# A change to a kernel

A Trainium2 kernel in raw Bass. Each change is traced through the code before it is run; then its result is given, and at the end why.

## The inputs

The reference program's inputs, by name, type and shape:

~~~text
L0_attn_x: float32 [2, 1024, 128]
L0_attn_Wq: float32 [128, 128]
L0_attn_bq: float32 [128]
L0_attn_Wk: float32 [128, 128]
L0_attn_bk: float32 [128]
L0_attn_Wv: float32 [128, 128]
L0_attn_bv: float32 [128]
L0_ffn_router_w: float32 [8, 128]
L0_ffn_w1: float32 [8, 128, 512]
L0_ffn_b1: float32 [8, 512]
L0_ffn_w2: float32 [8, 512, 128]
L0_ffn_b2: float32 [8, 128]
L0_c: float32 [2, 128]
L0_wmod: float32 [128, 768]
L1_attn_Wq: float32 [128, 1024]
L1_attn_Wk: float32 [128, 1024]
L1_attn_Wv: float32 [128, 1024]
L1_attn_Wo: float32 [1024, 128]
L1_attn_rel_emb: float32 [32, 16]
L1_ffn_wi: float32 [512, 128]
L1_ffn_bi: float32 [512]
L1_ffn_wo: float32 [128, 512]
L1_ffn_bo: float32 [128]
L1_ffn_lora_A: float32 [8, 16, 128]
L1_ffn_lora_B: float32 [8, 512, 16]
L1_ffn_gate_w: float32 [8, 128]
L1_ffn_gate_b: float32 [8]
L1_c: float32 [2, 128]
L1_wmod: float32 [128, 768]
~~~

## The kernel

This version passes the check below. Parts that the changes do not touch are left out, as marked.

~~~python
from contextlib import ExitStack
import numpy as np
import concourse.bass as bass
from concourse import mybir
F32 = mybir.dt.float32
F32R = mybir.dt.float32r
BF16 = mybir.dt.bfloat16
U32 = mybir.dt.uint32
ALU = mybir.AluOpType
ACT = mybir.ActivationFunctionType
AX = mybir.AxisListType
P = 128
B, S, D = 2, 1024, 128
TB = S // P
NT = B * TB
E = 8
F = 512
FC = F // P
N = B * S
CAP = -(-3 * N // (2 * E))
CT = CAP // P
H, DK = 16, 64
PAIRS = H // 2
R = 16
BUCKETS = 32
EPS = 1e-5
QK_SCALE = float(D) ** -0.5
NEG = -3.0e38
VEC = 2048
STRIP = S + (TB - 1) * P
CK = 512
STEPS = 4 * TB
UNIT = 2 * TB
ROWS = 64
def rel_one_hot():
    hot = np.zeros((BUCKETS, VEC), np.float32)
    for col in range(VEC - 1):
        rel = col - (S - 1)
        n = abs(rel)
        if n < 8:
            bucket = n
        else:
            bucket = min(8 + (n * n // 64).bit_length() - 1, 15)
        hot[bucket + (16 if rel > 0 else 0), col] = 1.0
    return hot
def build(nc, rel_hot, L0_attn_x, L0_attn_Wq, L0_attn_bq, L0_attn_Wk, L0_attn_bk, L0_attn_Wv, L0_attn_bv,
          L0_ffn_router_w, L0_ffn_w1, L0_ffn_b1, L0_ffn_w2, L0_ffn_b2, L0_c, L0_wmod,
          L1_attn_Wq, L1_attn_Wk, L1_attn_Wv, L1_attn_Wo, L1_attn_rel_emb,
          L1_ffn_wi, L1_ffn_bi, L1_ffn_wo, L1_ffn_bo, L1_ffn_lora_A, L1_ffn_lora_B,
          L1_ffn_gate_w, L1_ffn_gate_b, L1_c, L1_wmod, out):
    with ExitStack() as ctx:
        ctx.enter_context(nc.allow_non_contiguous_dma(reason="small weight rearrangements"))
        def sb(name, shape, dt=F32):
            return ctx.enter_context(nc.sbuf_tensor(name, shape, dt))
        def ps(name, cols):
            return ctx.enter_context(nc.psum_tensor(name, [P, cols], F32))
        def sem(name):
            return ctx.enter_context(nc.semaphore(name))
        slots_in = nc.dram_tensor("slots_in", (E * CAP + N, D), F32, kind="Internal").ap()
        slots_out = nc.dram_tensor("slots_out", (E * CAP, D), F32, kind="Internal").ap()
        x_saved = nc.dram_tensor("x_saved", (N, D), F32, kind="Internal").ap().rearrange("(t p) d -> p t d", p=P)
        bias_vec = nc.dram_tensor("bias_vec", (H, VEC), F32, kind="Internal")
        with nc.sbuf_tensor("x", [P, NT, D], F32) as x:
            pass
        h_high = sb("h_high", [P, N], F32R)
        with nc.sbuf_tensor("arena", [P, PAIRS * N], F32) as arena:
            pass
# ... lines 68 to 71 left out
        ident = sb("ident", [P, P])
        mod = sb("mod", [P, 2, B, 4, D])
        modc = sb("modc", [P, 2, 4, B])
        bst = sb("bst", [P, NT, 6])
# ... lines 76 to 78 left out
        probsT = sb("probsT", [P, 2, 2, TB, P])
        QS = sb("QS", [P, 2, 2, S], F32R)
        KS = sb("KS", [P, 2, 2, 2, S], F32R)
# ... lines 82 to 93 left out
        ctxT = arena[:, :].rearrange("p (a n) -> p a n", a=PAIRS)
        def part(region, at, n):
            return region[:, at:at + n]
        w1 = part(arena, 0, E * F).rearrange("p (e f) -> p e f", e=E)
        w2 = part(arena, 4096, E * F).rearrange("p (e c d) -> p e c d", e=E, c=FC)
        slotT = part(arena, 8192, E * CAP)
        slot_rows = part(arena, 11264, E * CAP).rearrange("p (t d) -> p t d", t=E * CT)
        wmod = [part(arena, 14336, 768), part(arena, 15104, 768)]
        siluT = part(arena, 15872, 4)
        before = part(arena, 15876, 64).bitcast(BF16)
# ... lines 104 to 144 left out
        SC = [ps("SC0", 2 * 512), ps("SC1", 2 * 512)]
        PT = [ps("PTA", 512), ps("PTB", 512)]
        CX = ps("CX", 512)
        MI = ps("MI", 512)
        CX0 = [CX[:, 0:P], MI[:, 0:P]]
        four = [PT[0][:, :], PT[1][:, :], CX[:, :], MI[:, :]]
        four_sc = [SC[0][:, 0:512], SC[0][:, 512:1024], SC[1][:, 0:512], SC[1][:, 512:1024]]
        sems = {}
        def ev(name):
            if name not in sems:
                sems[name] = ctx.enter_context(nc.semaphore("s_" + name))
            return sems[name]
        C_B1, C_BQ, C_BK, C_BI, C_C, C_RW, C_GW, NROWS = 0, 32, 33, 34, 38, 42, 50, 58
        WI, LA, WO, LB = 0, 4, 5, 9
        def bc_rows(ap, n):
            return ap.unsqueeze(2).to_broadcast([ap.shape[0], ap.shape[1], n])
        def bc_tiles(ap, n):
            return ap.unsqueeze(1).to_broadcast([ap.shape[0], n, ap.shape[1]])
        def tiles(b):
            return slice(b * TB, (b + 1) * TB)
        fills0 = [(kind, b, half) for b in range(B) for kind in "qkv" for half in range(2)]
        def out_of(f):
            mine = [g for g in range(f + 1) if (fills0[g][0] == "v") == (fills0[f][0] == "v")]
            return ("v0_out" if fills0[f][0] == "v" else "qk0_out"), len(mine)
        def load_strips(sp, copy, p):
            sp.dma_start(strips[:, copy, :, :],
                         bass.AP(bias_vec, p * (2 * VEC), [[1, P], [VEC, 2], [1, STRIP]])).then_inc(ev("strips%d" % copy), 16)
        def load_weights(sp, p):
            for n, w in enumerate((L1_attn_Wq, L1_attn_Wk, L1_attn_Wv)):
                sp.dma_start(wpair[:, n, :], w[:, bass.ts(p, P)]).then_inc(ev("ld_pair"), 16)
        def stack_half(sp, u, half):
            b, n = (u % 2, u) if isinstance(u, int) else (u[1], 2 * u[0] + u[1])
            for k in range(2):
                sp.wait_ge(ev("low_out"), 4 * n + 2 * half + k + 1)
                at = slice(half * 512, half * 512 + 512)
                for hd in range(2):
                    mine = slice(hd * DK, hd * DK + DK)
                    for side in range(2):
                        rows_ = slice(side * DK, side * DK + DK)
                        if k == 0:
                            sp.dma_start(QS[rows_, b, hd, at].bitcast(F32),
                                         stage_of(u, half)[mine, side, :].bitcast(F32)).then_inc(ev("stacked_q"), 16)
                        else:
                            sp.dma_start(KS[rows_, b, hd, :, at].bitcast(F32),
                                         stage_of(u, half)[mine, 2:4, :].bitcast(F32)).then_inc(ev("stacked_k"), 16)
        def pair_dma(sp, p, last=False):
            sp.wait_ge(ev("scores"), STEPS * p)
            for half in range(2):
                stack_half(sp, (p, 1), half)
            if last:
                return
            sp.wait_ge(ev("proj_full"), 12 * p + 12)
            load_weights(sp, p + 1)
            sp.wait_ge(ev("nmax_done"), STEPS * p + UNIT)
            load_strips(sp, 0, p + 1)
            for half in range(2):
# ... lines 201 to 204 left out
        def chunk_bank(u, c):
            return four[c % 4] if isinstance(u, int) else MI[:, :]
        def stage_of(u, q):
            return stage1 if isinstance(u, int) and q == 1 else stage[:, :, :]
        def has_chunk(i, last):
            return i < STEPS and i % 2 == 0 and i % UNIT < 12 and not (last and i >= UNIT)
        def act_chunk(act, u, c):
            b, n = (u % 2, u) if isinstance(u, int) else (u[1], 2 * u[0] + u[1])
            kind, q = chunks[c]
            act.wait_ge(ev("proj_full"), 6 * n + c + 1)
            if kind == "v":
                act.copy(V1[:, b, 4 * q:4 * q + 4, :].rearrange("p t d -> p (t d)"), chunk_bank(u, c)).then_inc(ev("high_out"), 1)
                return
            k = 0 if kind == "q" else 2
            if not isinstance(u, int):
                act.wait_ge(ev("stacked_" + kind), 64 * (2 * n + q))
            act.mul(stage_of(u, q)[:, k, :], chunk_bank(u, c), -1.0 if kind == "q" else 1.0).then_inc(ev("high_out"), 1)
        def act_step(act, p, i, first=False, last=False):
            n = STEPS * p + i
            G = STEPS // 2
            if i % 2 == 0 and not (first and i < 4) and i < STEPS + 4:
                g = i // 2 - 2
                act.wait_ge(ev("r_full"), G * p + g + 1)
                if not (first and g < 2):
                    act.wait_ge(ev("ctx_out"), G * p + g - 1)
                act.copy(Rsb[:, g % 2, :], MI[:, 0:P]).then_inc(ev("r_out"), 1)
            if not (first and i < 2) and i < STEPS + 2:
                j = (i - 2) % STEPS
                act.wait_ge(ev("ptA_full"), n - 1)
                if not (first and i < 6):
                    act.wait_ge(ev("pv_done"), G * p + (i - 2) // 2 - 1)
                act.copy(probsT[:, (j // 2) % 2, j % 2, 0:4, :].rearrange("p k q -> p (k q)"),
                         PT[0][:, :]).then_inc(ev("ptA_out"), 1)
            if i < STEPS:
                act.wait_ge(ev("nmax_done"), n + 1)
                if not (first and i < 2):
                    act.wait_ge(ev("ptB_full"), n - 1)
                act.activation(probs[:, i % 2, :], SC[i % 2][:, :], ACT.Exp, bias=nmax[:, i % 4:i % 4 + 1],
                               scale=-1.0, accum_out=rsum[:, i % 4:i % 4 + 1]).then_inc(ev("exp_done"), 1)
            if has_chunk(i, last):
                act_chunk(act, (p + i // UNIT, (i // UNIT + 1) % 2), i % UNIT // 2)
        def pair_act(act, p, first=False, last=False):
            for i in range(STEPS):
                act_step(act, p, i, first, last)
        def dve_chunk(dve, u, c):
            n = u if isinstance(u, int) else 2 * u[0] + u[1]
            kind, q = chunks[c]
            if kind == "v":
                return
            k = 0 if kind == "q" else 2
            dve.wait_ge(ev("high_out"), 6 * n + c + 1)
            dve.scalar_tensor_tensor(out=stage_of(u, q)[:, k + 1, :], in0=chunk_bank(u, c), scalar=-1.0 if kind == "q" else 1.0,
                                     in1=stage_of(u, q)[:, k, :].bitcast(F32), op0=ALU.mult, op1=ALU.subtract).then_inc(ev("low_out"), 1)
        def dve_step(dve, p, i, first=False, last=False):
            n = STEPS * p + i
            if i % 2 == 0 and not (first and i < 6):
# ... lines 261 to 263 left out
                gg = g % (STEPS // 2)
                pair = p if g >= 0 else p - 1
                dve.tensor_tensor(arena[:, bass.ds(pair * N + gg * P, P)],
                                  bass.AP(CX, P - 1, [[512, P], [-1, P]]),
                                  bass.AP(Rsb, (g % 2) * P + P - 1, [[2 * P, P], [-1, P]]), ALU.mult).then_inc(ev("ctx_out"), 1)
            if i < STEPS:
                b, qt, hd = i // UNIT, (i % UNIT) // 2, i % 2
                dve.wait_ge(ev("scores"), n + 1)
                if i % UNIT == 0:
                    dve.wait_ge(ev("strips%d" % b), 16 * (p + 1) if isinstance(p, int) else p * 16 + 16)
                at = (TB - 1 - qt) * P
                dve.sem_inc(ev("minimum_started"), 1)
                dve.tensor_tensor_reduce(SC[hd][:, :], SC[hd][:, :], strips[:, b, hd, at:at + S], 1.0, 3.4e38,
                                         ALU.add, ALU.min, nmax[:, i % 4:i % 4 + 1]).then_inc(ev("nmax_done"), 1)
            if not (first and i < 2) and i < STEPS + 2:
                j = (i - 2) % STEPS
                dve.wait_ge(ev("ptB_full"), n - 1)
                if not (first and i < 6):
                    dve.wait_ge(ev("pv_done"), STEPS // 2 * p + (i - 2) // 2 - 1)
                dve.tensor_copy(probsT[:, (j // 2) % 2, j % 2, 4:8, :].rearrange("p k q -> p (k q)"),
                                PT[1][:, :]).then_inc(ev("ptB_out"), 1)
            if has_chunk(i, last):
                dve_chunk(dve, (p + i // UNIT, (i // UNIT + 1) % 2), i % UNIT // 2)
            if i % 2 == 0 and not (first and i < 2) and i < STEPS + 2:
                j = (i - 2) % 4
                dve.wait_ge(ev("exp_done"), n)
                if not (first and i < 6):
                    dve.wait_ge(ev("r_full"), STEPS // 2 * p + i // 2 - 2)
                dve.reciprocal(rinv[:, j:j + 2], rsum[:, j:j + 2]).then_inc(ev("rinv_small"), 1)
                dve.wait_ge(ev("rinv_small"), STEPS // 2 * p + i // 2)
                dve.tensor_copy(rwide[:, j // 2, :, :], rinv[:, j:j + 2].unsqueeze(2).to_broadcast([P, 2, DK])).then_inc(ev("rinv_done"), 1)
        def pair_dve(dve, p, first=False, last=False):
            for i in range(STEPS):
                dve_step(dve, p, i, first, last)
        def pe_chunk(pe, u, c):
            b, n = (u % 2, u) if isinstance(u, int) else (u[1], 2 * u[0] + u[1])
            kind, q = chunks[c]
            if c == 0 and b == 0:
                pe.wait_ge(ev("w_split"), (u[0] if not isinstance(u, int) else 0) + 1)
            bank = chunk_bank(u, c)
            if isinstance(u, int):
                if c >= 4:
                    pe.wait_ge(ev("low_out"), c - 3)
            elif c >= 1 and chunks[c - 1][0] != "v":
                pe.wait_ge(ev("low_out"), 4 * n + c)
            else:
                pe.wait_ge(ev("high_out"), 6 * n + c)
            at = b * S + q * CK
            if kind == "v":
                for t in range(4):
                    ins = pe.matmul(bank[:, t * P:(t + 1) * P], hT[:, at + t * P:at + (t + 1) * P], wpair[:, 2, :],
                                    start=True, stop=True)
            else:
                for n, (hp, wp) in enumerate(((0, 0), (1, 0), (0, 1))):
                    rhs = h_parts[hp][:, at:at + CK]
                    if kind == "q":
                        rhs = bass.AP(h_parts[hp], at + P - 1, [[N, P], [P, CK // P], [-1, P]])
                    ins = pe.matmul(bank, wsplit[:, wp, "qk".index(kind), :], rhs, start=(n == 0), stop=(n == 2))
            ins.then_inc(ev("proj_full"), 1)
        def pe_step(pe, p, i, first=False, last=False):
            n = STEPS * p + i
            G = STEPS // 2
            if i < STEPS:
                b, qt, hd = i // UNIT, (i % UNIT) // 2, i % 2
                if i % UNIT == 0:
                    pe.wait_ge(ev("stacked_q"), p * 256 + 128 * (b + 1))
                    pe.wait_ge(ev("stacked_k"), p * 256 + 128 * (b + 1))
                if not (first and i < 2):
                    pe.wait_ge(ev("exp_done"), n - 1)
                lhs = QS[:, b, hd, qt * P:(qt + 1) * P]
                for k in range(2):
                    for part_ in range(2):
                        ins = pe.matmul(SC[hd][:, k * 512:(k + 1) * 512], lhs, KS[:, b, hd, part_, k * 512:(k + 1) * 512],
                                        start=(part_ == 0), stop=(part_ == 1))
                ins.then_inc(ev("scores"), 1)
            if not (first and i < 2) and i < STEPS + 2:
                j = (i - 2) % STEPS
                pe.wait_ge(ev("exp_done"), n - 1)
                for half in range(2):
                    if not (first and i < 3):
                        pe.wait_ge(ev("ptA_out" if half == 0 else "ptB_out"), n - 2)
                    for t in range(4):
                        ins = pe.transpose(PT[half][:, t * P:(t + 1) * P],
                                           probs[:, j % 2, (4 * half + t) * P:(4 * half + t + 1) * P], ident[:, :])
                    ins.then_inc(ev("ptA_full" if half == 0 else "ptB_full"), 1)
            if has_chunk(i, last):
                if not (first and i < 4):
                    pe.wait_ge(ev("r_out"), G * p + i // 2 - 1)
                pe_chunk(pe, (p + i // UNIT, (i // UNIT + 1) % 2), i % UNIT // 2)
            if not (first and i < 4):
                g, half = i // 2 - 2, i % 2
                gg = g % G
                vb = gg // TB
                pe.wait_ge(ev("ptA_out" if half == 0 else "ptB_out"), STEPS * p + 2 * g + 2)
                if half == 0 and not (first and g < 1):
                    pe.wait_ge(ev("ctx_out"), G * p + g)
# ... lines 360 to 366 left out
            if i % 2 == 1 and not (first and i < 3) and i < STEPS + 3:
# ... lines 368 to 377 left out
                pe.transpose(MI[:, 0:P], rwide[:, g % 2, :, :].rearrange("p h d -> p (h d)"),
                             ident[:, :]).then_inc(ev("r_full"), 1)
        def pair_pe(pe, p, first=False, last=False):
            for i in range(STEPS):
                pe_step(pe, p, i, first, last)
        block = ctx.enter_context(nc.Block())
        @block.sync
        def _(sp):
# ... lines 386 to 390 left out
            sp.dma_start(rows[C_C + 2:C_C + 4, :], L1_c).then_inc(ev("ld_rows"), 16)
            sp.dma_start(rows[C_RW:C_RW + E, :], L0_ffn_router_w).then_inc(ev("ld_rows"), 16)
            sp.dma_start(rows[C_GW:C_GW + E, :], L1_ffn_gate_w).then_inc(ev("ld_rows"), 16)
            for b in range(B):
# ... lines 395 to 405 left out
            sp.wait_ge(ev("zeros"), 1)
            sp.dma_start(slots_in[0:E * CAP, :].rearrange("(p r) d -> p (r d)", p=P), zero_rows).then_inc(ev("slots_zeroed"), 16)
            sp.wait_ge(ev("vec_ready"), 4)
            sp.dma_start(bias_vec.ap(), vec_sb).then_inc(ev("vec_stored"), 16)
            sp.wait_ge(ev("vec_stored"), 16)
            load_weights(sp, 0)
            sp.wait_ge(ev("pv0"), NT)
            sp.wait_ge(ev("scores0"), NT)
            load_strips(sp, 0, 0)
            load_strips(sp, 1, 0)
            sp.wait_ge(ev("scattered"), 16 * NT)
            sp.dma_start(slot_rows, slots_in[0:E * CAP, :].rearrange("(t p) d -> p t d", p=P)).then_inc(ev("slots_loaded"), 16)
            for e in range(E):
                sp.wait_ge(ev("expert_out"), e + 1)
                sp.dma_start(slots_out[e * CAP:(e + 1) * CAP, :].rearrange("(t p) d -> p t d", p=P),
                             slot_rows[:, e * CT:(e + 1) * CT, :]).then_inc(ev("slots_stored"), 16)
            for b in range(B):
                sp.wait_ge(ev("x_quarter"), 2 * b + 2)
                sp.dma_start(x_saved[:, tiles(b), :], x[:, tiles(b), :]).then_inc(ev("x_saved%d" % b), 16)
            for half in range(2):
                stack_half(sp, 0, half)
# ... lines 427 to 452 left out
            def link(ins):
                steps[0] += 1
                ins.then_inc(ev("pool_step"), 1)
                pool.wait_ge(ev("pool_step"), steps[0])
# ... lines 457 to 518 left out
        def _(act):
# ... lines 520 to 524 left out
            act.copy(w0T.rearrange("p w d -> p (w d)"), SC[0][:, 0:384]).then_inc(ev("w0T_ready"), 1)
            def norm_roots(n, batches=(0, 1)):
                for b in batches:
                    act.wait_ge(ev("var_ready"), 2 * n + b + 1)
                    act.activation(st[:, 3, tiles(b)], st[:, 2, tiles(b)], ACT.Sqrt).then_inc(ev("root_ready"), 1)
            def norm_out(n, batches=(0, 1)):
                layer, m = n // 2, 2 * (n % 2)
                if n == 0:
                    act.wait_ge(ev("modc_ready"), 2)
                for k in [2 * b + half for b in batches for half in range(2)]:
                    act.wait_ge(ev("h_turned"), 4 * n + k + 1)
                    act.activation(hT[:, k * 512:(k + 1) * 512], four_sc[k], ACT.Identity,
                                   scale=modc[:, layer, m + 1, k // 2:k // 2 + 1],
                                   bias=modc[:, layer, m, k // 2:k // 2 + 1]).then_inc(ev("hT_ready"), 1)
                    if n == 2:
                        act.wait_ge(ev("hT_ready"), 4 * n + k + 1)
                        act.wait_ge(ev("x_saved%d" % (k // 2)), 16)
                        act.copy(h_high[:, k * 512:(k + 1) * 512], hT[:, k * 512:(k + 1) * 512]).then_inc(ev("h_high"), 1)
            norm_roots(0)
            for k in range(4):
                act.wait_ge(ev("mod_full"), k + 1)
                act.copy(mod[:, k // 2, k % 2, :, :].rearrange("p m d -> p (m d)"), four_sc[k]).then_inc(ev("mod_copied"), 1)
            norm_out(0)
            for k in range(4):
                act.wait_ge(ev("vec_full"), k + 1)
                act.mul(vec_sb[:, k * 512:(k + 1) * 512], four[k][0:H, :], -1.0).then_inc(ev("vec_ready"), 1)
            act.wait_ge(ev("gates_ready"), 1)
            n_qk = 0
# ... lines 553 to 567 left out
                                   scale=QK_SCALE, accum_out=rsum[:, i % 8:i % 8 + 1]).then_inc(ev("exp0"), 1)
                if i >= 2:
                    j = i - 2
                    m = min(j % TB + 1, 4)
                    act.wait_ge(ev("pt0A_full"), j + 1)
                    if j >= 4:
                        act.wait_ge(ev("pv0"), j - 3)
                    act.copy(tmp[:, (j % 4) * TB:(j % 4) * TB + m, :].rearrange("p k q -> p (k q)"),
                             PT[0][:, 0:m * P]).then_inc(ev("pt0A_out"), 1)
            norm_roots(1)
            norm_out(1)
            act.wait_ge(ev("logits_shifted"), 1)
            act.activation(rt[:, 1, :, :], rt[:, 0, :, :], ACT.Exp).then_inc(ev("router_exp"), 1)
            for k in range(0, 6, 2):
                act.wait_ge(ev("slots_turned"), k + 1)
                act.copy(slotT[:, k * 512:(k + 1) * 512], four[k % 4]).then_inc(ev("slotT_act"), 1)
            for e in range(E):
                for c in range(FC):
                    act.wait_ge(ev("hidden_full"), e * FC + c + 1)
                    if e >= 2:
                        act.wait_ge(ev("expert_full"), e - 1)
                    act.activation(gelu[:, e % 2, c, 0:CAP], four_sc[c][:, 0:CAP], ACT.Gelu,
                                   bias=cols[:, e * FC + c:e * FC + c + 1]).then_inc(ev("gelu_out"), 1)
            norm_roots(2, (0,))
            norm_out(2, (0,))
            for c in range(6):
                act_chunk(act, 0, c)
                if c == 0:
                    norm_roots(2, (1,))
            norm_out(2, (1,))
            pair_act(act, 0, first=True)
            with act.Fori(1, PAIRS - 1) as p:
                pair_act(act, p)
            pair_act(act, PAIRS - 1, last=True)
            for i in range(STEPS, STEPS + 5):
                act_step(act, PAIRS - 1, i)
            norm_roots(3, (0,))
            act.wait_ge(ev("ffn_turned"), 1)
            act.copy(wT[:, 0:8, :].rearrange("p w d -> p (w d)"), SC[0][:, :]).then_inc(ev("wT_ready"), 1)
            act.copy(wT[:, 8:13, :].rearrange("p w d -> p (w d)"), SC[1][:, 0:640]).then_inc(ev("wT_ready"), 1)
            norm_roots(3, (1,))
            norm_out(3)
            act.wait_ge(ev("logits_shifted"), 2)
            act.activation(rt[:, 1, :, :], rt[:, 0, :, :], ACT.Exp).then_inc(ev("router_exp"), 1)
            for k in range(4):
                act.wait_ge(ev("low_full"), k + 1)
                if k >= 1:
                    act.wait_ge(ev("masked"), 2 * k)
                act.copy(lowrank[0], MI[:, :]).then_inc(ev("low_ready"), 1)
                for j in range(2):
                    for c in range(FC):
                        n = k * 8 + j * FC + c
                        act.wait_ge(ev("inter_full"), n + 1)
                        if k >= 1 and j == 0 and c == 0:
                            act.wait_ge(ev("y_full"), k)
                        act.activation(act_r[:, j, c, :], four_sc[n % 4], ACT.Relu,
                                       bias=cols[:, C_BI + c:C_BI + c + 1]).then_inc(ev("relu_out"), 1)
        @block.vector
        def _(dve):
            steps = [0]
            def link(ins):
                steps[0] += 1
                ins.then_inc(ev("dve_step"), 1)
                dve.wait_ge(ev("dve_step"), steps[0])
# ... lines 632 to 634 left out
            link(dve.reciprocal(siluT, siluT))
            tt(siluT, siluT, cols[:, C_C:C_C + 4], ALU.mult).then_inc(ev("silu_ready"), 1)
            def norm_variance(n, b):
                for t in range(b * TB, b * TB + TB):
                    ins = dve.bn_aggr(mv[:, t, :], bst[:, t, :])
                link(ins)
                ts(st[:, 2, tiles(b)], mv[:, tiles(b), 1], EPS, None, ALU.add).then_inc(ev("var_ready"), 1)
            def norm_stats(n, batches=(0, 1)):
                for b in batches:
                    if n == 0:
                        dve.wait_ge(ev("ld_x%d" % b), 16)
                    for t in range(b * TB, b * TB + TB):
                        ins = dve.bn_stats(bst[:, t, :], x[:, t, :])
                    link(ins)
                    norm_variance(n, b)
            def norm_rows(n, batches=(0, 1)):
                for b in batches:
                    dve.wait_ge(ev("var_ready"), 2 * n + b + 1)
                    dve.wait_ge(ev("root_ready"), 2 * n + b + 1)
                    root, var = st[:, 3, tiles(b)], st[:, 2, tiles(b)]
                    link(dve.reciprocal(st[:, 4, tiles(b)], root))
                    link(tt(st[:, 4, tiles(b)], st[:, 4, tiles(b)], var, ALU.mult))
                    link(tt(st[:, 4, tiles(b)], st[:, 4, tiles(b)], root, ALU.add))
                    link(ts(st[:, 4, tiles(b)], st[:, 4, tiles(b)], 0.5, None, ALU.mult))
                    link(dve.reciprocal(st[:, 5, tiles(b)], st[:, 4, tiles(b)]))
                    for t in range(b * TB, b * TB + TB):
                        ins = ts(h[:, t, :], x[:, t, :], mv[:, t, 0:1], st[:, 5, t:t + 1], ALU.subtract, ALU.mult)
                        if t % 4 == 3:
                            ins.then_inc(ev("h_ready"), 1)
# ... lines 664 to 675 left out
            link(tt(gates, g_up, g_down, ALU.add))
            ts(mod[:, 0, :, 2, :], mod[:, 0, :, 2, :], 1.0, None, ALU.add).then_inc(ev("gates_ready"), 1)
            dve.wait_ge(ev("gates_ready"), 1)
            dve.wait_ge(ev("ld_bv"), 16)
# ... lines 680 to 687 left out
            for i in range(NT + 4):
                if i < NT:
# ... lines 690 to 692 left out
                    link(red(st[:, 6, i:i + 1], SC[i % 2][:, 0:w], AX.X, ALU.max))
                    ts(nmax[:, i % 4:i % 4 + 1], st[:, 6, i:i + 1], -QK_SCALE, None, ALU.mult).then_inc(ev("nmax0"), 1)
                if 2 <= i < NT + 2:
                    j = i - 2
# ... lines 697 to 703 left out
                if i >= 4:
                    j = i - 4
                    dve.wait_ge(ev("pv0"), j + 1)
                    link(dve.reciprocal(rinv[:, j % 4:j % 4 + 1], rsum[:, j % 8:j % 8 + 1]))
                    link(dve.scalar_tensor_tensor(out=Rsb[:, 0, :], in0=CX0[j % 2],
                                                  scalar=rinv[:, j % 4:j % 4 + 1], in1=mod[:, 0, j // TB, 0, :],
                                                  op0=ALU.mult, op1=ALU.mult))
                    ins = tt(x[:, j, :], x[:, j, :], Rsb[:, 0, :], ALU.add)
                    ins.then_inc(ev("att0_out"), 1)
                    dve.wait_ge(ev("att0_out"), j + 1)
                if i == TB + 4:
                    norm_stats(1, (0,))
            norm_stats(1, (1,))
            norm_rows(1)
            def router_probs(n):
                lg = MI[:, 0:NT * E].rearrange("p (t e) -> p t e", e=E)
                dve.wait_ge(ev("logits_full"), n + 1)
                if n == 1:
                    dve.wait_ge(ev("ld_ffn"), 16 * 9)
                    link(tt(rt[:, 0, :, :], lg, bc_tiles(gbb, NT), ALU.add))
                else:
                    link(dve.tensor_copy(rt[:, 0, :, :], lg))
                link(red(st[:, 7, :], rt[:, 0, :, :], AX.X, ALU.max))
                tt(rt[:, 0, :, :], rt[:, 0, :, :], bc_rows(st[:, 7, :], E), ALU.subtract).then_inc(ev("logits_shifted"), 1)
                dve.wait_ge(ev("router_exp"), n + 1)
                link(red(st[:, 6, :], rt[:, 1, :, :], AX.X, ALU.add))
                link(dve.reciprocal(st[:, 6, :], st[:, 6, :]))
                link(tt(rt[:, 0, :, :], rt[:, 1, :, :], bc_rows(st[:, 6, :], E), ALU.mult))
            def first_max(best, hot):
                link(red(best, rt[:, 0, :, :], AX.X, ALU.max))
                link(tt(rt[:, 1, :, :], rt[:, 0, :, :], bc_rows(best, E), ALU.is_equal))
                link(tt(rt[:, 1, :, :], rt[:, 1, :, :], bc_tiles(iota8, NT), ALU.mult))
                link(red(st[:, 6, :], rt[:, 1, :, :], AX.X, ALU.min))
                link(tt(hot, bc_tiles(iota8, NT), bc_rows(st[:, 6, :], E), ALU.is_equal))
# ... lines 738 to 753 left out
            for k in range(1, 6, 2):
                dve.wait_ge(ev("slots_turned"), k + 1)
                dve.tensor_copy(slotT[:, k * 512:(k + 1) * 512], four[k % 4]).then_inc(ev("slotT_dve"), 1)
            dve.wait_ge(ev("ld_b2"), 16)
            for e in range(E):
                dve.wait_ge(ev("expert_full"), e + 1)
                tt(slot_rows[:, e * CT:(e + 1) * CT, :], PT[e % 2][:, 0:CAP].rearrange("p (t d) -> p t d", d=D),
                   bc_tiles(b2b[:, e, :], CT), ALU.add).then_inc(ev("expert_out"), 1)
            for b in range(B):
                for q in (2 * b, 2 * b + 1):
# ... lines 764 to 776 left out
                if b == 0:
                    norm_rows(2, (0,))
            for c in range(3):
                dve_chunk(dve, 0, c)
            norm_rows(2, (1,))
            for c in range(3, 6):
                dve_chunk(dve, 0, c)
            pair_dve(dve, 0, first=True)
            with dve.Fori(1, PAIRS - 1) as p:
                pair_dve(dve, p)
            pair_dve(dve, PAIRS - 1, last=True)
            for i in range(STEPS, STEPS + 6):
                dve_step(dve, PAIRS - 1, i)
            dve.wait_ge(ev("x_back"), 16)
            for k in range(4):
                dve.wait_ge(ev("wo_full"), k + 1)
                y = tmp1[:, 0:4, :]
                link(tt(y, four[k].rearrange("p (t d) -> p t d", d=D), bc_tiles(mod[:, 1, k // 2, 0, :], 4), ALU.mult))
                link(tt(x[:, 4 * k:4 * k + 4, :], x[:, 4 * k:4 * k + 4, :], y, ALU.add))
                if k % 2 == 1:
                    norm_stats(3, (k // 2,))
                    norm_rows(3, (k // 2,))
            router_probs(1)
            first_max(st[:, 7, :], rt[:, 2, :, :])
            link(dve.scalar_tensor_tensor(out=rt[:, 0, :, :], in0=rt[:, 2, :, :], scalar=-2.0, in1=rt[:, 0, :, :],
                                          op0=ALU.mult, op1=ALU.add))
            first_max(st[:, 5, :], rt[:, 3, :, :])
            link(tt(rt[:, 3, :, :], rt[:, 3, :, :], rt[:, 2, :, :], ALU.subtract))
            ts(st[:, 4, :], st[:, 5, :], 1.0, None, ALU.mult).then_inc(ev("hot2_ready"), 1)
            dve.wait_ge(ev("hot2_ready"), 1)
            link(tt(st[:, 7, :], st[:, 7, :], st[:, 5, :], ALU.add))
            def write_out(k):
                dve.wait_ge(ev("y_full"), k + 1)
                y = h[:, 4 * k:4 * k + 4, :]
                dve.scalar_tensor_tensor(out=y, in0=bc_tiles(bob, 4), scalar=2.0,
                                         in1=CX[:, :].rearrange("p (t d) -> p t d", d=D), op0=ALU.mult, op1=ALU.add).then_inc(ev("y_out"), 1)
                dve.wait_ge(ev("y_out"), k + 1)
                for t in range(4):
                    ins = dve.scalar_tensor_tensor(out=y[:, t, :], in0=y[:, t, :], scalar=st[:, 7, 4 * k + t:4 * k + t + 1],
                                                   in1=mod[:, 1, k // 2, 3, :], op0=ALU.mult, op1=ALU.mult)
                link(ins)
                tt(x[:, 4 * k:4 * k + 4, :], x[:, 4 * k:4 * k + 4, :], y, ALU.add).then_inc(ev("y_ready"), 1)
            def spread(k):
                for j in range(2):
                    dve.tensor_copy(hot_wide[:, j, :, :].rearrange("p t (e r) -> p t e r", e=E),
                                    rt[:, 2 + j, 4 * k:4 * k + 4, :].unsqueeze(3).to_broadcast([P, 4, E, R])).then_inc(ev("hot_wide"), 1)
            spread(0)
            for k in range(4):
# ... lines 825 to 827 left out
                for j in range(2):
# ... lines 829 to 831 left out
                    tt(masked[:, j, 0, :], PT[j][:, :], lowrank[0].bitcast(F32), ALU.mult)
                    tt(masked[:, j, 1, :], PT[j][:, :], lowrank[1].bitcast(F32), ALU.mult).then_inc(ev("masked"), 1)
                if k + 1 < 4:
                    spread(k + 1)
# ... lines 836 to 842 left out
        def _(pe):
            mm = pe.matmul
            def keep_clock(bank, n):
                for _ in range(n):
                    mm(bank[:, 0:P], ident[:, :], ident[:, :], start=True, stop=True)
# ... lines 848 to 868 left out
            ins.then_inc(ev("modc_full"), 1)
            def norm(n, batches=(0, 1)):
                for k in [2 * b + half for b in batches for half in range(2)]:
                    if k > 0 and n != 2:
                        keep_clock(four_sc[k], 7 if k == 2 else 2)
                    pe.wait_ge(ev("h_ready"), 4 * n + k + 1)
                    for t in range(4):
                        ins = pe.transpose(four_sc[k][:, t * P:(t + 1) * P], h[:, 4 * k + t, :], ident[:, :])
                    ins.then_inc(ev("h_turned"), 1)
# ... lines 878 to 882 left out
            for k in range(4):
                mm(four[k][0:H, :], rel_sb, hot_sb[:, k * 512:(k + 1) * 512], start=True, stop=True).then_inc(ev("vec_full"), 1)
            pe.wait_ge(ev("vec_ready"), 4)
            for f, (kind, b, half) in enumerate(fills0):
# ... lines 887 to 933 left out
                    if nB:
                        pe.wait_ge(ev("pt0B_out"), nB)
                    if j >= 2:
                        pe.wait_ge(ev("att0_out"), j - 1)
                    n = j % TB + 1
                    for t in range(n):
                        ins = mm(CX0[j % 2], tmp[:, (j % 4) * TB + t, :],
                                 v0[:, j // TB * TB + t, :], start=(t == 0), stop=(t == n - 1))
                    ins.then_inc(ev("pv0"), 1)
            keep_clock(four_sc[3], 32)
            norm(1)
            def logits(n, col, batches=(0, 1)):
                keep_clock(four[0], 4)
                pe.wait_ge(ev("hT_ready"), 4 * (2 * n + 1) + 2 * batches[-1] + 2)
                for t in range(batches[0] * TB, batches[-1] * TB + TB):
                    ins = mm(MI[:, t * E:(t + 1) * E], hT[:, t * P:(t + 1) * P], cols[:, col:col + E], start=True, stop=True)
                if batches[-1] == 1:
                    ins.then_inc(ev("logits_full"), 1)
            logits(0, C_RW)
            pe.wait_ge(ev("hot_ready"), 1)
            for t in range(NT):
                mm(MI[:, P + t * E:2 * P], ones, hot1b[:, t:t + 1, :].to_broadcast([P, NT - t, E]),
                   start=(t == 0), stop=False, skip_group_check=True)
            ins = mm(MI[:, P:2 * P], before, hot1b[:, 1:, :].rearrange("p t e -> p (t e)"), start=False, stop=True,
                     skip_group_check=True)
            ins.then_inc(ev("ranks_full"), 1)
            pe.wait_ge(ev("scattered"), 16 * NT)
            keep_clock(four_sc[3], 8)
            pe.wait_ge(ev("slots_loaded"), 16)
            pe.wait_ge(ev("slot_numbers"), 1)
            for k in range(6):
                if k >= 4:
                    pe.wait_ge(ev("slotT_act" if k % 2 == 0 else "slotT_dve"), (k - 4) // 2 + 1)
                for t in range(4):
                    ins = pe.transpose(four[k % 4][:, t * P:(t + 1) * P], slot_rows[:, 4 * k + t, :], ident[:, :])
                ins.then_inc(ev("slots_turned"), 1)
            pe.wait_ge(ev("slotT_act"), 3)
            pe.wait_ge(ev("slotT_dve"), 3)
            pe.wait_ge(ev("ld_w1"), 16)
            pe.wait_ge(ev("ld_w2"), 16)
            for e in range(E + 1):
                if e < E:
                    for c in range(FC):
                        if e >= 1:
                            pe.wait_ge(ev("gelu_out"), (e - 1) * FC + c + 1)
                        mm(four_sc[c][:, 0:CAP], w1[:, e, c * P:(c + 1) * P], slotT[:, e * CAP:(e + 1) * CAP],
                           start=True, stop=True).then_inc(ev("hidden_full"), 1)
                if e >= 1:
# ... lines 982 to 1009 left out
            for k in range(4):
                for t in range(4):
                    for a in range(PAIRS):
                        lhs = ctxT[:, a, (4 * k + t) * P:(4 * k + t + 1) * P]
                        ins = mm(four[k][:, t * P:(t + 1) * P], lhs, woall[:, a, :], start=(a == 0), stop=(a == PAIRS - 1))
                ins.then_inc(ev("wo_full"), 1)
            pe.wait_ge(ev("ld_ffn"), 16 * 9)
            for n in range(13):
                ins = pe.transpose(SC[n // 8][:, (n % 8) * P:(n % 8) * P + P], raw[:, n, :], ident[:, :])
            ins.then_inc(ev("ffn_turned"), 1)
            pe.wait_ge(ev("wT_ready"), 2)
            for b in range(B):
                norm(3, (b,))
                logits(1, C_GW, (b,))
            def base(k):
                pe.wait_ge(ev("ffn_h_split"), k + 1)
                for c in range(FC):
                    if k >= 1:
                        pe.wait_ge(ev("relu_out"), 8 * k - 3 + c)
                    for n, (wp, hp) in enumerate(passes):
                        mm(four_sc[c], w_parts[:, 0, wp, c * P:(c + 1) * P], h_ffn[hp][:, k * 512:(k + 1) * 512],
                           start=(n == 0), stop=False, skip_group_check=True)
            pe.wait_ge(ev("ffn_w_split"), 2)
            base(0)
            pe.wait_ge(ev("logits_shifted"), 2)
            def choices(k):
# ... lines 1036 to 1038 left out
                for j in range(2):
                    if k == 0 and j == 0:
                        keep_clock(CX, 10)
                    pe.wait_ge(ev("hot_wide"), 2 * k + j + 1)
                    if k >= 1:
# ... lines 1044 to 1071 left out
_INS = ['L0_attn_x', 'L0_attn_Wq', 'L0_attn_bq', 'L0_attn_Wk', 'L0_attn_bk', 'L0_attn_Wv', 'L0_attn_bv',
# ... lines 1073 to 1076 left out
def kernel(**inputs):
# ... lines 1078 to 1082 left out
    for name in ["rel_hot"] + _INS:
        a = rel_one_hot() if name == "rel_hot" else np.ascontiguousarray(inputs[name])
        arrays["in_" + name] = a
        args.append(nc.dram_tensor("in_" + name, a.shape, mybir.dt.from_np(a.dtype), kind="ExternalInput").ap())
    args.append(nc.dram_tensor("out_0", (B, S, D), F32, kind="ExternalOutput").ap())
# ... lines 1088 to 1091 left out
~~~

## The check

Each version is built for the chip and then run in the instruction-level simulator with its race detector on. The run must end, and the outputs must be finite and agree with the reference within bounds. A version can fail by a data race, a semaphore race, a deadlock, NaN or inf, wrong values, a read of memory that it has not written, or a refusal by the build. The simulator fills memory that was never written with NaN and refuses most reads of bytes that still belong to an earlier tile. The race detector takes semaphore waits and drains, with what follows from them, as order. Queue order serves between TensorE's matmuls and transposes, except in the row-tile case below; on another engine it does not order a compute instruction's write after an earlier compute instruction's read, whatever the distance. It also counts as data races, when nothing orders them, two engines on one PSUM bank and 32-partition quadrant, reads included; two matmuls from different row tiles of one tiling mode into one bank and quadrant; and two Pool instructions in which different Q7 cores both read or both write the same 16 partitions, the cores being counted from each operand's start partition. A wait on an engine's compute instruction covers its earlier compute instructions. Most reads of SBUF or PSUM bytes last written under another tensor's name are refused, padding included.

## Change 1, to the kernel above

~~~diff
--- before.py
+++ after.py
@@ -54,8 +54,6 @@
             return ctx.enter_context(nc.sbuf_tensor(name, shape, dt))
         def ps(name, cols):
             return ctx.enter_context(nc.psum_tensor(name, [P, cols], F32))
-        def sem(name):
-            return ctx.enter_context(nc.semaphore(name))
         slots_in = nc.dram_tensor("slots_in", (E * CAP + N, D), F32, kind="Internal").ap()
         slots_out = nc.dram_tensor("slots_out", (E * CAP, D), F32, kind="Internal").ap()
         x_saved = nc.dram_tensor("x_saved", (N, D), F32, kind="Internal").ap().rearrange("(t p) d -> p t d", p=P)
@@ -174,7 +172,8 @@
                 sp.dma_start(wpair[:, n, :], w[:, bass.ts(p, P)]).then_inc(ev("ld_pair"), 16)
         def stack_half(sp, u, half):
             b, n = (u % 2, u) if isinstance(u, int) else (u[1], 2 * u[0] + u[1])
-            for k in range(2):
+            first = isinstance(u, int)
+            for k in ((1, 0) if first and half == 1 else (0, 1)):
                 sp.wait_ge(ev("low_out"), 4 * n + 2 * half + k + 1)
                 at = slice(half * 512, half * 512 + 512)
                 for hd in range(2):
@@ -183,7 +182,8 @@
                         rows_ = slice(side * DK, side * DK + DK)
                         if k == 0:
                             sp.dma_start(QS[rows_, b, hd, at].bitcast(F32),
-                                         stage_of(u, half)[mine, side, :].bitcast(F32)).then_inc(ev("stacked_q"), 16)
+                                         stage_of(u, half)[mine, side, :].bitcast(F32)).then_inc(
+                                             ev("first_q%d" % half if first else "stacked_q"), 16)
                         else:
                             sp.dma_start(KS[rows_, b, hd, :, at].bitcast(F32),
                                          stage_of(u, half)[mine, 2:4, :].bitcast(F32)).then_inc(ev("stacked_k"), 16)
@@ -217,7 +217,12 @@
                 return
             k = 0 if kind == "q" else 2
             if not isinstance(u, int):
-                act.wait_ge(ev("stacked_" + kind), 64 * (2 * n + q))
+                if kind == "k":
+                    act.wait_ge(ev("stacked_k"), 64 * (2 * n + q))
+                elif isinstance(n, int) and n == 1 and q == 0:
+                    act.wait_ge(ev("first_q0"), 64)
+                else:
+                    act.wait_ge(ev("stacked_q"), 64 * (2 * n + q) - 128)
             act.mul(stage_of(u, q)[:, k, :], chunk_bank(u, c), -1.0 if kind == "q" else 1.0).then_inc(ev("high_out"), 1)
         def act_step(act, p, i, first=False, last=False):
             n = STEPS * p + i
@@ -231,6 +236,8 @@
             if not (first and i < 2) and i < STEPS + 2:
                 j = (i - 2) % STEPS
                 act.wait_ge(ev("ptA_full"), n - 1)
+                if first and i == 4:
+                    act.wait_ge(ev("first_q1"), 64)
                 if not (first and i < 6):
                     act.wait_ge(ev("pv_done"), G * p + (i - 2) // 2 - 1)
                 act.copy(probsT[:, (j // 2) % 2, j % 2, 0:4, :].rearrange("p k q -> p (k q)"),
@@ -278,6 +285,8 @@
             if not (first and i < 2) and i < STEPS + 2:
                 j = (i - 2) % STEPS
                 dve.wait_ge(ev("ptB_full"), n - 1)
+                if first and i == 4:
+                    dve.wait_ge(ev("first_q1"), 64)
                 if not (first and i < 6):
                     dve.wait_ge(ev("pv_done"), STEPS // 2 * p + (i - 2) // 2 - 1)
                 dve.tensor_copy(probsT[:, (j // 2) % 2, j % 2, 4:8, :].rearrange("p k q -> p (k q)"),
@@ -325,8 +334,11 @@
             G = STEPS // 2
             if i < STEPS:
                 b, qt, hd = i // UNIT, (i % UNIT) // 2, i % 2
+                if first and i in (0, TB):
+                    pe.wait_ge(ev("first_q%d" % (i // TB)), 64)
+                elif i % UNIT == 0:
+                    pe.wait_ge(ev("stacked_q"), p * 256 + 128 * b)
                 if i % UNIT == 0:
-                    pe.wait_ge(ev("stacked_q"), p * 256 + 128 * (b + 1))
                     pe.wait_ge(ev("stacked_k"), p * 256 + 128 * (b + 1))
                 if not (first and i < 2):
                     pe.wait_ge(ev("exp_done"), n - 1)
@@ -414,7 +426,10 @@
             load_strips(sp, 0, 0)
             load_strips(sp, 1, 0)
             sp.wait_ge(ev("scattered"), 16 * NT)
-            sp.dma_start(slot_rows, slots_in[0:E * CAP, :].rearrange("(t p) d -> p t d", p=P)).then_inc(ev("slots_loaded"), 16)
+            for half in range(2):
+                at = half * E * CT // 2
+                sp.dma_start(slot_rows[:, at:at + E * CT // 2, :],
+                             slots_in[at * P:(at + E * CT // 2) * P, :].rearrange("(t p) d -> p t d", p=P)).then_inc(ev("slots_loaded%d" % half), 16)
             for e in range(E):
                 sp.wait_ge(ev("expert_out"), e + 1)
                 sp.dma_start(slots_out[e * CAP:(e + 1) * CAP, :].rearrange("(t p) d -> p t d", p=P),
@@ -574,8 +589,9 @@
                         act.wait_ge(ev("pv0"), j - 3)
                     act.copy(tmp[:, (j % 4) * TB:(j % 4) * TB + m, :].rearrange("p k q -> p (k q)"),
                              PT[0][:, 0:m * P]).then_inc(ev("pt0A_out"), 1)
-            norm_roots(1)
-            norm_out(1)
+            for b in range(B):
+                norm_roots(1, (b,))
+                norm_out(1, (b,))
             act.wait_ge(ev("logits_shifted"), 1)
             act.activation(rt[:, 1, :, :], rt[:, 0, :, :], ACT.Exp).then_inc(ev("router_exp"), 1)
             for k in range(0, 6, 2):
@@ -605,8 +621,9 @@
             act.wait_ge(ev("ffn_turned"), 1)
             act.copy(wT[:, 0:8, :].rearrange("p w d -> p (w d)"), SC[0][:, :]).then_inc(ev("wT_ready"), 1)
             act.copy(wT[:, 8:13, :].rearrange("p w d -> p (w d)"), SC[1][:, 0:640]).then_inc(ev("wT_ready"), 1)
+            norm_out(3, (0,))
             norm_roots(3, (1,))
-            norm_out(3)
+            norm_out(3, (1,))
             act.wait_ge(ev("logits_shifted"), 2)
             act.activation(rt[:, 1, :, :], rt[:, 0, :, :], ACT.Exp).then_inc(ev("router_exp"), 1)
             for k in range(4):
@@ -713,8 +730,9 @@
                     dve.wait_ge(ev("att0_out"), j + 1)
                 if i == TB + 4:
                     norm_stats(1, (0,))
+            norm_rows(1, (0,))
             norm_stats(1, (1,))
-            norm_rows(1)
+            norm_rows(1, (1,))
             def router_probs(n):
                 lg = MI[:, 0:NT * E].rearrange("p (t e) -> p t e", e=E)
                 dve.wait_ge(ev("logits_full"), n + 1)
@@ -791,7 +809,8 @@
             for k in range(4):
                 dve.wait_ge(ev("wo_full"), k + 1)
                 y = tmp1[:, 0:4, :]
-                link(tt(y, four[k].rearrange("p (t d) -> p t d", d=D), bc_tiles(mod[:, 1, k // 2, 0, :], 4), ALU.mult))
+                tt(y, four[k].rearrange("p (t d) -> p t d", d=D), bc_tiles(mod[:, 1, k // 2, 0, :], 4), ALU.mult).then_inc(ev("wo_out"), 1)
+                dve.wait_ge(ev("wo_out"), k + 1)
                 link(tt(x[:, 4 * k:4 * k + 4, :], x[:, 4 * k:4 * k + 4, :], y, ALU.add))
                 if k % 2 == 1:
                     norm_stats(3, (k // 2,))
@@ -940,8 +959,7 @@
                         ins = mm(CX0[j % 2], tmp[:, (j % 4) * TB + t, :],
                                  v0[:, j // TB * TB + t, :], start=(t == 0), stop=(t == n - 1))
                     ins.then_inc(ev("pv0"), 1)
-            keep_clock(four_sc[3], 32)
-            norm(1)
+            keep_clock(four_sc[3], 14)
             def logits(n, col, batches=(0, 1)):
                 keep_clock(four[0], 4)
                 pe.wait_ge(ev("hT_ready"), 4 * (2 * n + 1) + 2 * batches[-1] + 2)
@@ -949,7 +967,9 @@
                     ins = mm(MI[:, t * E:(t + 1) * E], hT[:, t * P:(t + 1) * P], cols[:, col:col + E], start=True, stop=True)
                 if batches[-1] == 1:
                     ins.then_inc(ev("logits_full"), 1)
-            logits(0, C_RW)
+            for b in range(B):
+                norm(1, (b,))
+                logits(0, C_RW, (b,))
             pe.wait_ge(ev("hot_ready"), 1)
             for t in range(NT):
                 mm(MI[:, P + t * E:2 * P], ones, hot1b[:, t:t + 1, :].to_broadcast([P, NT - t, E]),
@@ -959,9 +979,11 @@
             ins.then_inc(ev("ranks_full"), 1)
             pe.wait_ge(ev("scattered"), 16 * NT)
             keep_clock(four_sc[3], 8)
-            pe.wait_ge(ev("slots_loaded"), 16)
+            pe.wait_ge(ev("slots_loaded0"), 16)
             pe.wait_ge(ev("slot_numbers"), 1)
             for k in range(6):
+                if k == 3:
+                    pe.wait_ge(ev("slots_loaded1"), 16)
                 if k >= 4:
                     pe.wait_ge(ev("slotT_act" if k % 2 == 0 else "slotT_dve"), (k - 4) // 2 + 1)
                 for t in range(4):
@@ -1020,6 +1042,7 @@
             pe.wait_ge(ev("wT_ready"), 2)
             for b in range(B):
                 norm(3, (b,))
+                pe.wait_ge(ev("wo_out"), 4)
                 logits(1, C_GW, (b,))
             def base(k):
                 pe.wait_ge(ev("ffn_h_split"), k + 1)
~~~

### Trace

1. Hunks in order.
- `sem` helper removed.
- `stack_half`: the first unit's half 1 goes K before Q, and its Q DMAs increment `first_q0`/`first_q1`.
- `act_chunk`: Q staging wait is `first_q0` for n=1, q=0, else `stacked_q` minus 128.
- `act_step`, `dve_step`: wait on `first_q1` at first i=4.
- `pe_step`: `first_q0` at i=0, `first_q1` at i=8, else `stacked_q` at `p*256+128*b`.
- `slot_rows` load split in two, on `slots_loaded0/1`.
- ACT, DVE and PE: norm 1 goes batch by batch. ACT's norm 3 output also does.
- DVE: `wo_out` replaces one link. PE: `keep_clock` 32 becomes 14, router logits are split, and a `wo_out` wait comes before `logits(1, ...)`.

2. `sem(name)`: every printed semaphore comes from `ev(...)` or `nc.semaphore`. Net new names: `first_q0`, `first_q1`, one for the slots split, and `wo_out`, so four. The Trainium skill's overview gives 256 semaphores per core, of which some are reserved. The printed names stay below that.

3. Q counts for unit 0. Each half issues 2 hd × 2 sides = 4 DMAs, so `first_q0` ends at 64 and `first_q1` at 64. Each wait asks for the full total, so no partial completion can meet it. The DMA page's warning about in-flight DMAs sharing a semaphore applies only below the total. K still gives 4 × 16 per half, and PE's i=0 wait is `stacked_k` ≥ 128, all eight DMAs. In half 1 SP waits `low_out` 4 (K), then 3 (Q). DVE produced both, so the reversed order blocks nothing.

4. Does PE read Q before it lands? i=0..7 gives qt=0..3, columns 0..511, which is half 0. The reversed projection uses `[P, CK // P], [-1, P]`, reversing only inside each 128 block, so no row crosses halves. i=8 gives qt=4, the first tile of half 1, and waits `first_q1` 64. Both batches of i cover `hd` 0 and 1, whose DMAs are in the same counts. Closed.

5. Later Q counts. p=0, i=16: b=1, wait 128. Unit (0,1) gives 128. p=1, i=0: wait 256, units (0,1) and (1,0). p=7, i=16: 1920, units 1 to 15 = 15 × 128 = 1920. All exact.

6. Staging reuse. n=1, q=0 writes `stage[:, 0]`, whose last reader is unit 0's half 0: `first_q0` 64. Unit 0's half 1 used `stage1`, so it is not a reader here. n=1, q=1: 64·3−128 = 64, the four DMAs of (0,1) half 0. Could half 1's DMAs fill that count? They need `low_out` for that chunk, which comes after this ACT write, so no. n=2, q=0: 128. n=15, q=1: 64·31−128 = 1856 = 29 × 64, units 1..14 (28 halves) plus half 0 of 15. In the `Fori` n is symbolic and takes the else arm. n is at least 3 there, so the special case is not missed. The K arm is unchanged at 128 for n=1.

7. What did the old i=0 wait on all Q also protect? `stage1` is read by half 1's Q DMAs, and the new i=4 waits point to `probsT`. Its declaration is left out. `stage1` needs 4 × 512 = 2048 floats. `probsT[:, 1]` is 2 × 8 × 128 = 2048 floats. At i=2,3, j=0,1 writes `probsT[:, 0]`. At i=4, j=2 gives index 1, and i=5 the same index. ACT and DVE each wait `first_q1` before their i=4 copies, so both writers are ordered. K's reads of `stage1` are ordered through PE's `stacked_k` 128 and `scores`. Under that placement it closes. SP gets to `first_q1` with no need of i=4, so no cycle.

8. Does the next pair overwrite QS b=0 too early? The lines that hold this stack are partly left out (`pair_dma`). Its source chunk (1,0) is made at i ≥ 16, after PE's i=8 wait on `first_q1` and the b=0 scores that DVE and ACT consumed. Closed from printed lines.

9. Slots. CAP=384, CT=3, E·CT=24, so halves are tiles 0..11 and 12..23, DRAM rows 0..1535 and 1536..3071. PE k=0,1,2 reads tiles 0..11. k=3 waits `slots_loaded1` first. DVE's overwrite of `slot_rows` waits `expert_full`, after all transposes. Both DMAs are issued after `scattered` 256. Closed.

10. Norm 1, deadlock question. DVE: stats batch 0 at i=12 gives `var_ready` 3. After the loop `norm_rows(1,(0,))` waits `root_ready` 3, from ACT `norm_roots(1,(0,))`. ACT then waits `h_turned` 5 and 6. PE needs `h_ready` 5 and 6, which DVE has given. ACT's next `norm_roots(1,(1,))` waits `var_ready` 4, given by DVE without ACT's output. `norm_rows(1,(1,))` waits `root_ready` 4. No cycle.

11. Norm 1, same-engine hazards on DVE. Batch 0's unlinked final `ts` reads `mv` and `st[:,5]` of tiles 0..7. `norm_stats(1,(1,))` writes `bst`, `mv`, `st[:,2]` of tiles 8..15, all disjoint. The attention loop ends with `wait_ge(ev("att0_out"), j + 1)` at j=15, covering earlier DVE work before `h` is written.

12. Split logits in PSUM. `logits(0, C_RW, (0,))` clocks `four[0]` (PTA) and writes MI columns 0..63 after `hT_ready` 6. ACT's last PTA read preceded the final `pv0`, through `pt0A_out` (that PE wait is partly left out). DVE's last MI read (j=15) precedes `h_ready` 5, which PE already waited. The second batch waits `hT_ready` 8 and writes columns 64..127. Each matmul is single with start=True. The Trainium skill's PSUM page says the flag clears bits, not data, so batch 0 survives. ACT reads SC0 while PE clocks and turns into `four_sc[2]`, `[3]` in SC1: other banks. `keep_clock(four_sc[3], 14)` writes the same bank as before.

13. Norm 3. ACT `norm_out(3,(0,))` waits `h_turned` 13, 14. PE `norm(3,(0,))` needs `h_ready` 13, 14, which DVE gives at k=1. Only then comes PE's `wo_out` ≥ 4, which DVE reaches from `wo_full` 3, 4, issued before. `root_ready` 8 needs ACT past `norm_out(3,(0,))`, needing only PE work ahead of the `wo_out` wait. No cycle.

14. Is MI (`four[3]`) still being read when batch 0 logits start? Batch 0 `hT_ready` no longer implies this, since ACT does not wait `var_ready` 8 first. The added `wo_out` 4 covers DVE's four PSUM reads, before `keep_clock(four[0], 4)` as well. `y` is read after `wait_ge(ev("wo_out"), k + 1)`, and its rewrite follows the linked x update. SC banks: wT copies are waited by `wT_ready` 2 before the transposes. hT's earlier PE readers are covered by `h_turned`. Any Pool reader is in left-out lines.

15. Forecast. All printed counts meet their waits exactly, and no cycle appears. The riskiest new access is the i=4 `probsT` copy over `stage1`, closed by `wait_ge(ev("first_q1"), 64)` on both ACT and DVE. Next is the early layer-1 logits into MI, closed by `wait_ge(ev("wo_out"), 4)`. What remains is the unseen placement of `stage1` and any hidden wait on the old names. A pass is forecast.

Verdict before the run: it passes the check (chance of passing: 85 in 100).

### Result

The version passed the check.

## Why change 1 passed

A near version failed with a data race:

~~~text
RaceCondition: Single-core race (core 0)
WRITE(probsT) without proper synchronization with prior op READ(probsT) that updates s_first_q1 to 16, but this WRITE only waited on s_first_q1 >= 0. The prior op is SDMA packets on HWDGE queue of SP (qSPDynamicHW) engines 0,1,2,3,4,5,6,7,8,9,10,11,12,13,14,15 (#51 on engine 0).
Prior Instruction I-124 :  SP DMACopy wait:S[s_low_out]>=3 out=[dt.float32@QS_set+512:[[4096, 64], [1, 512]]] in=[dt.float32@probsT_set+2048:[[4096, 64], [1, 512]]] queue=qSPDynamicHW mode=Copy oob_is_err=True cce_op=AluOpType.bypass single_packet=False ant_dge_precooked=False  update:S[s_first_q1]+=16
[cut]
~~~

From that version to this one:

~~~diff
--- before.py
+++ after.py
@@ -55,6 +55,4 @@
         def ps(name, cols):
             return ctx.enter_context(nc.psum_tensor(name, [P, cols], F32))
-        def sem(name):
-            return ctx.enter_context(nc.semaphore(name))
         slots_in = nc.dram_tensor("slots_in", (E * CAP + N, D), F32, kind="Internal").ap()
         slots_out = nc.dram_tensor("slots_out", (E * CAP, D), F32, kind="Internal").ap()
@@ -239,4 +237,6 @@
                 j = (i - 2) % STEPS
                 act.wait_ge(ev("ptA_full"), n - 1)
+                if first and i == 4:
+                    act.wait_ge(ev("first_q1"), 64)
                 if not (first and i < 6):
                     act.wait_ge(ev("pv_done"), G * p + (i - 2) // 2 - 1)
@@ -286,4 +286,6 @@
                 j = (i - 2) % STEPS
                 dve.wait_ge(ev("ptB_full"), n - 1)
+                if first and i == 4:
+                    dve.wait_ge(ev("first_q1"), 64)
                 if not (first and i < 6):
                     dve.wait_ge(ev("pv_done"), STEPS // 2 * p + (i - 2) // 2 - 1)
~~~

The weakest place is the reuse of `stage1`. The near version's message shows SP's Q DMA reading `probsT_set+2048` while waiting `s_low_out>=3`. That is unit 0, half 1, k=0, and offset 2048 is where `probsT[:, 1]` starts (2 × 8 × 128 floats).

In the kernel before the change, PE's first step waited for `stacked_q` at 128, all eight Q DMAs of unit 0. Every score, exp, transpose and `probsT` copy followed it. The change narrows this to `first_q0` at i=0. `first_q1` is not met by PE until i=8. The copies at i=4 and 5 (j=2 and 3) already write index 1.

`if first and i == 4:` with a wait on `first_q1` at 64 restores the order on ACT (blocks 0..3) and on DVE (blocks 4..7). 64 is the full total of four DMAs. Without these waits the message reports the write as having waited only on `s_first_q1 >= 0`. K's reads stay covered by `stacked_k` at 128 on PE.

The deciding rule is the checker's, seen in the message: a compute write needs a wait that covers the earlier SP DMA read. The skill's DMA page agrees that the completion semaphore is the order available. The message does not name the writing engine; ACT and DVE both lack the wait there.

On a chip. No chip run of this version is shown, and a pass in the simulator leaves that open.

The trace in hindsight. The forecast was right. Step 7 decided it: it asked what the removed wait had protected, and closed both writers at i=4. It guessed the placement of `stage1` from sizes because the declaration is left out; the near version's message confirms it. Step 6 is inexact in "unchanged at 128 for n=1": `64 * (2 * n + q)` gives 128 for q=0 and 192 for q=1. Step 12 is wrong that ACT reads SC0 while PE clocks and turns into `four_sc[2]` and `[3]`: PE's `logits(0, C_RW, (0,))` waits `hT_ready` 6, which covers both of ACT's SC0 reads, before `norm(1, (1,))` starts. Its conclusion that there is no conflict stands. The other counts recompute as written: 1920 and 1856 for unit 15, `hT_ready` 6 and 8, four net new semaphore names. Steps 8, 12 and 14 lean partly on left-out lines. The pass settles, for the checker, the doubts about hidden waits on old names and Pool readers.

To carry over. When a wait for a whole set of DMAs is split so that compute starts on a part, list the buffers that the later DMAs still read, and check that each engine that overwrites them is ordered after the full count of the later part, by its own wait or through another engine's.
